# A change to a kernel

A Trainium2 kernel in raw Bass for eight cores. Each change is traced through the code before it is run; then its result is given, and at the end why.

## The inputs

The reference program's inputs, by name, type and shape, before any split over the cores:

~~~text
L0_attn_x: float32 [8, 2048, 1024]
L0_attn_fwd_a_logit: float32 [1024]
L0_attn_fwd_Wx: float32 [1024, 1024]
L0_attn_fwd_bx: float32 [1024]
L0_attn_fwd_Wgx: float32 [1024, 1024]
L0_attn_fwd_bgx: float32 [1024]
L0_attn_fwd_Wga: float32 [1024, 1024]
L0_attn_fwd_bga: float32 [1024]
L0_attn_fwd_Wo: float32 [1024, 1024]
L0_attn_fwd_bo: float32 [1024]
L0_attn_bwd_a_logit: float32 [1024]
L0_attn_bwd_Wx: float32 [1024, 1024]
L0_attn_bwd_bx: float32 [1024]
L0_attn_bwd_Wgx: float32 [1024, 1024]
L0_attn_bwd_bgx: float32 [1024]
L0_attn_bwd_Wga: float32 [1024, 1024]
L0_attn_bwd_bga: float32 [1024]
L0_attn_bwd_Wo: float32 [1024, 1024]
L0_attn_bwd_bo: float32 [1024]
L0_attn_ld_W: float32 [1024, 1024]
L0_attn_ld_b: float32 [1024]
L0_ffn_weights: float32 [1024, 1024]
L0_ffn_scale: float32 [1024]
L0_ffn_bias: float32 [1024]
~~~

## The kernel

This version passes the check below.

~~~python
import numpy as np
import concourse.bass as bass
import concourse.mybir as mybir
from concourse.bass_utils import run_bass_kernel_spmd
F32 = mybir.dt.float32
BF16 = mybir.dt.bfloat16
AF = mybir.ActivationFunctionType
ALU = mybir.AluOpType
D = 1024
S = 2048
B = 8
CH = 8
NT = 4
EPS = 1e-5
VEC_NAMES = ["af", "ab", "bxf", "bxb", "bgxf", "bgxb", "bgaf", "bgab",
             "bof", "bob"]
VCOL = {n: i * 8 for i, n in enumerate(VEC_NAMES)}
W_NAMES = ["Wxf", "Wxb", "Wgxf", "Wgxb", "Wgaf", "Wgab", "Wof", "Wob", "Wld", "Wffn"]
PLAN = []
for q in range(4):
    PLAN += [("L", 4 * q), ("L", 4 * q + 1), ("L", 4 * q + 2)]
    if q < 3:
        PLAN += [("T", 4 * q, 0), ("L", 4 * q + 3)]
        for g in range(4):
            PLAN += [("W", q + 1, 2 * g), ("T", 4 * q + g, 1), ("W", q + 1, 2 * g + 1), ("F", 4 * q + g)]
            PLAN += [("T", 4 * q + g + 1, 0)] * (g < 3)
LAST = list(range(12, 16))
PLAN += [("F", 12), ("T", 13, None), ("L", 15), ("T", 14, None), ("F", 13), ("F", 14), ("F", 15)]
TAIL = PLAN.index(("L", 12))
PLAN_ACT = list(PLAN)
for i in range(1, len(PLAN)):
    if PLAN[i][0] == "T" and PLAN[i][1] < 12 and PLAN[i - 1][0] != "L":
        PLAN_ACT[i - 1], PLAN_ACT[i] = PLAN[i], PLAN[i - 1]
XORD = [(q, 0) for q in range(3)] + [(q, c) for q in range(3) for c in range(1, 4)] + [(3, c) for c in range(4)]
def build_program():
    nc = bass.Bass("TRN2", target_bir_lowering=False)
    x_hbm = nc.dram_tensor("x", [128, 4 * 4096], F32, kind="ExternalInput")
    xt_hbm = nc.dram_tensor("xt", [S, D], F32, kind="ExternalInput")
    rows_hbm = nc.dram_tensor("rows", [3, D], F32, kind="ExternalInput")
    w_hbm = {}
    for wn in W_NAMES:
        w_hbm[wn] = nc.dram_tensor(wn, [128, CH * D], F32, kind="ExternalInput")
    vecs_hbm = nc.dram_tensor("vecs", [128, 8 * len(VEC_NAMES)], F32, kind="ExternalInput")
    out_hbm = nc.dram_tensor("out", [S, D], F32, kind="ExternalOutput")
    A1 = nc.alloc_sbuf_tensor("A1", [128, 16384], BF16)
    A2 = nc.alloc_sbuf_tensor("A2", [128, 16384], BF16)
    A3 = nc.alloc_sbuf_tensor("A3", [128, 16384], BF16)
    A4 = nc.alloc_sbuf_tensor("A4", [128, 16384], BF16)
    A5 = nc.alloc_sbuf_tensor("A5", [128, 16384], BF16)
    SL = nc.alloc_sbuf_tensor("SL", [128, 4096], BF16)
    WO = nc.alloc_sbuf_tensor("WO", [128, 16384], BF16)
    ldb_sb = nc.alloc_sbuf_tensor("ldb_sb", [128, 1024], F32)
    unit_sb = nc.alloc_sbuf_tensor("unit_sb", [128, 128], BF16)
    wt_sb = nc.alloc_sbuf_tensor("wt_sb", [128, 512], F32)
    stat_sb = nc.alloc_sbuf_tensor("stat_sb", [128, 2 * 16 * 5], F32)
    vecs_sb = nc.alloc_sbuf_tensor("vecs_sb", [128, 8 * len(VEC_NAMES)], F32)
    dvec_sb = nc.alloc_sbuf_tensor("dvec_sb", [128, 48], F32)
    half_sb = nc.alloc_sbuf_tensor("half_sb", [128, 8], F32)
    ps = nc.alloc_psum_tensor("ps", [128, 4096], F32)
    def f32v(arena, byte_off, n):
        return arena.ap()[:, byte_off // 2: byte_off // 2 + 2 * n].bitcast(F32)
    def vcol(nm, o):
        return vecs_sb[:, VCOL[nm] + o: VCOL[nm] + o + 1]
    def bank(b, n=1):
        return ps.ap()[:, b * 512:(b + n) * 512]
    def wtile(base_ap, o, k):
        return base_ap[:, o * 1024 + k * 128: o * 1024 + (k + 1) * 128]
    def slab(wn, o):
        return w_hbm[wn].ap()[:, o * 1024:(o + 1) * 1024]
    def pair(ap2):
        return ap2.rearrange("p (c t) -> p c t", c=2)
    eps_ap = dvec_sb[:, 40:41]
    xp_ap = [f32v(A5, 4096 * i, 1024) for i in range(8)]
    xg3 = A1.ap().rearrange("p (k t) -> p k t", k=CH)
    gx_ap = [f32v(A4, 0, 2048), f32v(A5, 0, 2048)]
    ga_ap = [f32v(A4, 8192, 2048), f32v(A5, 8192, 2048)]
    ab_ap = [f32v(A4, 16384, 2048), f32v(A5, 16384, 2048)]
    slab_ap = [SL.ap()[:, i * 1024:(i + 1) * 1024] for i in range(4)]
    wof, wob = WO.ap()[:, 0:8192], WO.ap()[:, 8192:16384]
    wld = A3.ap()[:, 0:8192]
    def part(q, o):
        return f32v(WO, (8 * q + o) * 2048, 512) if q < 2 else f32v(A4, 16384 + o * 2048, 512)
    def wst(k):
        return f32v(A3, k * 4096, 1024)
    def rowslab(base, k):
        return base[:, k * 1024:(k + 1) * 1024]
    def wsg(k):
        return (A4 if k < 4 else A5).ap()[:, 12288 + (k % 4) * 1024: 12288 + (k % 4 + 1) * 1024]
    def xf(i):
        return f32v(SL, (i % 2) * 4096, 1024) if i in (2, 3) else f32v(A4, (i % 2) * 4096, 1024)
    def g2(k):
        return A5.ap()[:, k * 512:(k + 1) * 512]
    def xr(t):
        return f32v(A4, 8192 + (t % 4) * 4096, 1024)
    def x1(t):
        base = A5.ap()[:, 4096:8192] if t < 12 else A2.ap()[:, 0:4096]
        return base[:, (t % 4) * 1024:(t % 4 + 1) * 1024]
    def x1t(q):
        base = A5.ap()[:, 8192:12288] if q < 3 else A2.ap()[:, 4096:8192]
        return base.rearrange("p (k t) -> p k t", k=CH)
    def ff(t):
        if t >= 12:
            return f32v(A1, (t - 12) * 4096, 1024)
        return f32v(SL, (t % 4) * 4096, 1024) if t % 4 < 2 else f32v(A3, 8192 + (t % 4) * 4096, 1024)
    fsc_row, fbi_row = f32v(A3, 24576, 1024), f32v(A3, 28672, 1024)
    def stat(norm, t, j):
        c = (norm * 16 + t) * 5 + j
        return stat_sb[:, c:c + 1]
    def pair_stat(j):
        return stat_sb[:, 150 + j:156 + j:5]
    def tokens(hbm, t):
        return hbm.ap()[t * 128:(t + 1) * 128, :]
    TILES = [it for it in PLAN if it[0] in ("L", "F")]
    def tile_pair(it):
        return bank(4 + 2 * (TILES.index(it) % 2), 2)
    def half(ap, h):
        return ap[:, h * 512:(h + 1) * 512]
    def turn_bank(t, h):
        return bank(3) if t < 12 else bank(2 * (t % 2), 2)
    def wbank(q, o):
        return bank(o if q == 0 else (8 * q + o) % 3)
    sem = nc.alloc_semaphore
    d_vecs = sem("d_vecs")
    d_xp = [sem(f"d_xp{i}") for i in range(8)]
    d_xp0b = sem("d_xp0b")
    d_wx = [sem(f"d_wx{i}") for i in range(16)]
    d_slab = [sem(f"d_slab{i}") for i in range(4)]
    d_wo = [sem(f"d_wo{i}") for i in range(16)]
    d_wld = [sem(f"d_wld{i}") for i in range(8)]
    d_wt = sem("d_wt")
    d_xf = [sem(f"d_xf{i}") for i in range(4)]
    d_xr = [sem(f"d_xr{i}") for i in range(4)]
    d_rows = [sem(f"d_rows{i}") for i in range(3)]
    d_out = [sem(f"d_out{i}") for i in range(4)]
    d_last = [sem(f"d_last{i}") for i in range(len(LAST))]
    s_const = sem("s_const")
    s_ae = sem("s_ae")
    s_dvec = sem("s_dvec")
    s_warm = sem("s_warm")
    s_gelu = sem("s_gelu")
    s_wx = sem("s_wx")
    s_part = sem("s_part")
    s_part_dve = sem("s_part_dve")
    s_part_act = sem("s_part_act")
    s_p2 = sem("s_p2")
    s_xb = sem("s_xb")
    s_gx = sem("s_gx")
    s_ga = sem("s_ga")
    s_sig = sem("s_sig")
    s_a = sem("s_a")
    s_asq = sem("s_asq")
    s_t = sem("s_t")
    s_gxx = sem("s_gxx")
    s_xin = sem("s_xin")
    s_scan = sem("s_scan")
    s_sgn = sem("s_sgn")
    s_rows = sem("s_rows")
    s_wo = sem("s_wo")
    s_u = sem("s_u")
    s_g2 = sem("s_g2")
    s_xx = sem("s_xx")
    s_ld = sem("s_ld")
    s_r1 = sem("s_r1")
    s_sq1 = sem("s_sq1")
    s_m1 = sem("s_m1")
    s_var1 = sem("s_var1")
    s_ln1 = sem("s_ln1")
    s_rstd1 = sem("s_rstd1")
    s_x1 = sem("s_x1")
    s_unit = sem("s_unit")
    s_turn = sem("s_turn")
    s_x1t = sem("s_x1t")
    s_turn_end = sem("s_turn_end")
    s_x1t_end = sem("s_x1t_end")
    s_ff = sem("s_ff")
    s_fs = sem("s_fs")
    s_fb = sem("s_fb")
    s_rl = sem("s_rl")
    s_r2 = sem("s_r2")
    s_sq2 = sem("s_sq2")
    s_m2 = sem("s_m2")
    s_var2 = sem("s_var2")
    s_ln2 = sem("s_ln2")
    s_rstd2 = sem("s_rstd2")
    s_nm2 = sem("s_nm2")
    s_o = sem("s_o")
    s_mean_end = sem("s_mean_end")
    s_nm14 = sem("s_nm14")
    s_o14 = sem("s_o14")
    s_o_dve = sem("s_o_dve")
    s_ff15 = sem("s_ff15")
    s_fs15 = sem("s_fs15")
    s_fb15 = sem("s_fb15")
    s_rl15 = sem("s_rl15")
    s_r15 = sem("s_r15")
    s_sq15 = sem("s_sq15")
    s_m15 = sem("s_m15")
    s_var_end = sem("s_var_end")
    s_ln_end = sem("s_ln_end")
    s_rstd_end = sem("s_rstd_end")
    s_o15 = sem("s_o15")
    def store(e, t):
        e.wait_ge(s_o, t + 1)
        e.dma_start(tokens(out_hbm, t), ff(t)).then_inc(d_out[t % 4], 16)
    def load_xf(e, i):
        if i in (2, 3):
            e.wait_ge(s_gx, 16)
            e.wait_ge(s_ga, 16)
        if i >= 4:
            e.wait_ge(s_u, 2 * i - 6 if i < 6 else 2 * i - 2)
        e.dma_start(xf(i), x_hbm.ap()[:, i * 1024:(i + 1) * 1024]).then_inc(d_xf[i if i < 4 else i % 2], 16)
    def load_xr(e, t):
        e.dma_start(xr(t), tokens(xt_hbm, t)).then_inc(d_xr[t % 4], 16)
    def sync_program(e):
        def load_x(j):
            q, c = XORD[j]
            n = 4 * q + c
            e.dma_start(xp_ap[j % 8], x_hbm.ap()[:, n * 1024:(n + 1) * 1024]).then_inc(d_xp[j % 8], 16)
        def load_wx(k):
            e.dma_start(wst(k), slab("Wxf", k)).then_inc(d_wx[k], 16)
        x0 = x_hbm.ap()[:, 0:1024]
        e.dma_start(xp_ap[0][:, 0:512], x0[:, 0:512]).then_inc(d_xp[0], 16)
        load_wx(0)
        e.dma_start(xp_ap[0][:, 512:1024], x0[:, 512:1024]).then_inc(d_xp0b, 16)
        load_wx(1)
        load_x(1)
        load_x(2)
        for j in range(3, 6):
            load_wx(2 * j - 4)
            load_x(j)
            load_wx(2 * j - 3)
        for j in range(6, 16):
            if j >= 8:
                e.wait_ge(s_gelu, j - 6)
            load_x(j)
        e.dma_start(ldb_sb[:], row(0)).then_inc(d_rows[0], 16)
        for n in range(16):
            if n > 0:
                e.wait_ge(s_sgn, n)
            e.dma_start(wt_sb[:], w_hbm["Wffn"].ap()[:, n * 512:(n + 1) * 512]).then_inc(d_wt, 16)
        e.wait_ge(s_scan, 15)
        for i in range(4):
            load_xf(e, i)
        load_xr(e, 0)
        e.wait_ge(d_wld[4], 16)
        for t in range(1, 4):
            load_xr(e, t)
        load_xf(e, 4)
        load_xf(e, 5)
        e.wait_ge(s_gxx, 16)
        e.dma_start(fsc_row, row(1)).then_inc(d_rows[1], 16)
        e.dma_start(fbi_row, row(2)).then_inc(d_rows[2], 16)
        for t in range(16):
            e.wait_ge(s_x1, t + 1)
            if t < 12:
                load_xr(e, t + 4)
            if t % 4 == 3:
                for i in range(t + 3, min(t + 7, 16)):
                    load_xf(e, i)
        for t, s_applied, n in ((12, s_o_dve, 1), (13, s_o_dve, 2), (15, s_o15, 1), (14, s_o14, 1)):
            e.wait_ge(s_applied, n)
            e.dma_start(tokens(out_hbm, t), ff(t)).then_inc(d_last[t - LAST[0]], 16)
        for i in range(len(LAST)):
            e.wait_ge(d_last[i], 16)
    def row(j):
        return bass.AP(rows_hbm, j * D, [[0, 128], [1, D]])
    def gpsimd_program(e):
        e.memset(unit_sb[:], 1.0).then_inc(s_unit, 1)
        e.wait_ge(s_unit, 1)
        e.affine_select(out=unit_sb[:], in_=unit_sb[:], pattern=[[1, 128]], compare_op=ALU.is_equal, fill=0.0,
                        base=0, channel_multiplier=-1).then_inc(s_unit, 1)
        for oc in range(CH):
            e.wait_ge(s_xb, 17 + oc)
            e.dma_start(A4.ap()[:, 8192 + oc * 1024: 8192 + (oc + 1) * 1024], slab("Wxb", oc)
                        ).then_inc(d_wx[8 + oc], 16)
        for n in range(16):
            o = n % CH
            names = ("Wgxf", "Wgaf") if n < 8 else ("Wgxb", "Wgab")
            if n >= 2:
                e.wait_ge(s_gx, n - 1)
            e.dma_start(slab_ap[n % 2], slab(names[0], o)).then_inc(d_slab[n % 2], 16)
            if n >= 2:
                e.wait_ge(s_ga, n - 1)
            e.dma_start(slab_ap[2 + n % 2], slab(names[1], o)).then_inc(d_slab[2 + n % 2], 16)
            if n == 0:
                e.wait_ge(s_xb, 16)
            e.dma_start(WO.ap()[:, n * 1024:(n + 1) * 1024], slab("Wof" if n < 8 else "Wob", o)
                        ).then_inc(d_wo[n], 16)
        e.wait_ge(s_ga, 16)
        e.wait_ge(s_gxx, 12)
        for k in range(CH):
            e.dma_start(rowslab(wld, k), slab("Wld", k)).then_inc(d_wld[k], 16)
        for t in range(LAST[0]):
            store(e, t)
        for i in range(4):
            e.wait_ge(d_out[i], 48)
    def tensor_program(e):
        def fwd(q, o, k):
            return e.matmul(bank(o), A4.ap()[:, k * 1024 + o * 128: k * 1024 + (o + 1) * 128],
                            A1.ap()[:, k * 2048 + q * 512: k * 2048 + (q + 1) * 512],
                            start=k == 0 or (k == 2 and q < 3), stop=k == CH - 1 or (k == 1 and q < 3))
        def part_out(n, o):
            e.wait_ge(s_part_act if o % 2 else s_part_dve, 4 * n + o // 2 + 1)
        for k in range(2):
            e.wait_ge(s_gelu, k + 1)
            e.wait_ge(s_wx, k + 1)
            for o in range(CH):
                mm = fwd(0, o, k)
                if k == 1:
                    mm.then_inc(s_part, 1)
        for q in range(1, 3):
            e.wait_ge(s_gelu, q + 2)
            for o in range(CH):
                part_out(q - 1, o)
                fwd(q, o, 0)
                fwd(q, o, 1).then_inc(s_part, 1)
        for k in range(2, CH):
            e.wait_ge(s_gelu, 4 + k // 2)
            e.wait_ge(s_wx, k + 1)
            for o in range(CH):
                if k == 2:
                    part_out(2, o)
                mm = fwd(0, o, k)
                if k == CH - 1:
                    mm.then_inc(s_p2, 1)
        for k in range(2, 6):
            e.wait_ge(s_gelu, 7 + k // 2)
            for o in range(4):
                if k == 2:
                    e.wait_ge(s_xb, o + 1)
                fwd(1, o, k)
        e.wait_ge(s_gelu, 10)
        for o in range(CH):
            if o >= 4:
                e.wait_ge(s_xb, o + 1)
            for k in range(6 if o < 4 else 2, CH):
                mm = fwd(1, o, k)
            mm.then_inc(s_p2, 1)
        for q in range(2, 4):
            for o in range(CH):
                e.wait_ge(s_xb, 8 * (q - 1) + o + 1)
                for k in range(2 if q == 2 else 0, CH):
                    if o == 0 and k % 2 == 0:
                        e.wait_ge(s_gelu, (10 if q == 2 else 14) + k // 2)
                    mm = fwd(q, o, k)
                mm.then_inc(s_p2, 1)
        for o in range(CH):
            e.wait_ge(d_wx[8 + o], 16)
            for q in range(4):
                u = 32 + 4 * o + q
                e.wait_ge(s_xb, u - 7)
                for k in range(CH):
                    mm = e.matmul(bank(u % 8), wtile(A4.ap()[:, 8192:16384], o, k),
                                  A1.ap()[:, k * 2048 + q * 512: k * 2048 + (q + 1) * 512],
                                  start=k == 0, stop=k == CH - 1)
                mm.then_inc(s_p2, 1)
        for n in range(16):
            xb = A2 if n < CH else A3
            for g in range(2):
                if n == 0:
                    e.wait_ge(s_xb, 60 + 4 * g)
                else:
                    e.wait_ge(s_sig, 2 * (n - 1) + g + 1)
                e.wait_ge(d_slab[2 * g + n % 2], 16 * (n // 2 + 1))
                for k in range(CH):
                    for t in range(NT):
                        mm = e.matmul(bank(4 * g + t), slab_ap[2 * g + n % 2][:, k * 128:(k + 1) * 128],
                                      xb.ap()[:, k * 2048 + t * 512: k * 2048 + (t + 1) * 512],
                                      start=k == 0, stop=k == CH - 1)
                mm.then_inc(s_ga if g else s_gx, 1)
        def hcol(arena, q, k):
            return arena.ap()[:, k * 2048 + q * 512: k * 2048 + (q + 1) * 512]
        e.wait_ge(s_scan, 8)
        for o in range(CH):
            e.wait_ge(s_sig, 31 + o // 4)
            e.wait_ge(d_wo[o], 16)
            for k in range(CH):
                e.matmul(bank(o), wtile(wof, o, k), hcol(A1, 0, k), start=k == 0, stop=False)
        for o in range(CH):
            e.wait_ge(d_wo[8 + o], 16)
            for k in range(CH):
                if o == 0:
                    e.wait_ge(s_scan, 8 + k + 1)
                mm = e.matmul(bank(o), wtile(wob, o, k), hcol(A2, 0, k), start=False, stop=k == CH - 1)
            mm.then_inc(s_wo, 1)
        def pair_free(it):
            i = TILES.index(it)
            if i < 2:
                e.wait_ge(s_g2, 6 + 2 * i)
            else:
                before = TILES[i - 2]
                e.wait_ge(s_r1 if before[0] == "L" else s_fs, before[1] + 1)
        def tile_matmuls(it, lhs, rhs, k):
            for h in range(2):
                mm = e.matmul(tile_pair(it)[:, h * 512:(h + 1) * 512], lhs, rhs[:, h * 512:(h + 1) * 512],
                              start=k == 0, stop=k == CH - 1)
            return mm
        def turn_whole(t):
            e.wait_ge(s_x1, t + 1)
            if t < 14:
                e.wait_ge(s_g2, 32)
                e.wait_ge(s_x1t, 24)
            else:
                e.wait_ge(s_x1t_end, t - 13)
            for k in range(CH):
                mm = e.matmul(turn_bank(t, None)[:, k * 128:(k + 1) * 128], x1(t)[:, k * 128:(k + 1) * 128],
                              unit_sb[:], start=True, stop=True)
            mm.then_inc(s_turn_end, 1)
        for it in PLAN:
            if it[0] == "W":
                q, o = it[1], it[2]
                e.wait_ge(s_g2, 8 * q + o - 2 if (q, o) >= (1, 3) else 3)
                for k in range(CH):
                    e.matmul(wbank(q, o), wtile(wof, o, k), hcol(A1, q, k), start=k == 0, stop=False)
                for k in range(CH):
                    mm = e.matmul(wbank(q, o), wtile(wob, o, k), hcol(A2, q, k), start=False, stop=k == CH - 1)
                mm.then_inc(s_wo, 1)
            elif it[0] == "L":
                t = it[1]
                q, c = t // 4, (t % 4) * 128
                pair_free(it)
                for k in range(CH):
                    if c == 0:
                        e.wait_ge(s_g2, 8 * q + k + 1)
                    if t == 0:
                        e.wait_ge(d_wld[k], 16)
                    mm = tile_matmuls(it, g2(k)[:, c:c + 128], rowslab(wld, k), k)
                    if t == 14 and k == 3:
                        turn_whole(12)
                mm.then_inc(s_ld, 1)
            elif it[0] == "T":
                t, h = it[1], it[2]
                n = 2 * t + (h or 0)
                if it == ("T", 0, 0):
                    e.wait_ge(s_unit, 2)
                    e.wait_ge(s_g2, 4)
                if t >= 12:
                    turn_whole(t)
                    continue
                if h == 0:
                    e.wait_ge(s_x1, t + 1)
                if 0 < n < 24:
                    e.wait_ge(s_x1t, n)
                for k in range(4 * h, 4 * h + 4):
                    c = k - 4 * h
                    mm = e.matmul(turn_bank(t, h)[:, c * 128:(c + 1) * 128], x1(t)[:, k * 128:(k + 1) * 128],
                                  unit_sb[:], start=True, stop=True)
                mm.then_inc(s_turn, 1)
            else:
                t = it[1]
                q, c = t // 4, (t % 4) * 128
                pair_free(it)
                if t < 12:
                    e.wait_ge(s_x1t, 2 * t + 2)
                else:
                    e.wait_ge(s_x1t_end, t - 11)
                if t == 0:
                    e.wait_ge(s_sgn, 16)
                if t < 15:
                    for k in range(CH):
                        mm = tile_matmuls(it, x1t(q)[:, k, c:c + 128], wsg(k), k)
                        if t == 14 and k == 3:
                            turn_whole(15)
                    mm.then_inc(s_ff, 1)
                else:
                    for h in range(2):
                        for k in range(CH):
                            mm = e.matmul(half(tile_pair(it), h), x1t(q)[:, k, c:c + 128], half(wsg(k), h),
                                          start=k == 0, stop=k == CH - 1)
                        mm.then_inc(s_ff15, 1)
    def scalar_program(e):
        e.dma_start(vecs_sb[:], vecs_hbm.ap()).then_inc(d_vecs, 16)
        e.wait_ge(s_const, 3)
        e.activation(dvec_sb[:, 43:44], dvec_sb[:, 42:43], AF.Gelu_apprx_tanh).then_inc(s_warm, 1)
        e.wait_ge(d_xp[0], 16)
        e.activation(xg3[:, 0, 0:512], xp_ap[0][:, 0:512], AF.Gelu_apprx_tanh).then_inc(s_gelu, 1)
        e.wait_ge(d_xp0b, 16)
        e.activation(xg3[:, 1, 0:512], xp_ap[0][:, 512:1024], AF.Gelu_apprx_tanh).then_inc(s_gelu, 1)
        def part_away(q, o):
            e.wait_ge(s_part, 8 * q + o + 1)
            e.activation(part(q, o), bank(o), AF.Identity).then_inc(s_part_act, 1)
        for j in range(1, 16):
            if j <= 3:
                part_away(j - 1, 1)
                part_away(j - 1, 3)
            q, c = XORD[j][0], 2 * XORD[j][1]
            e.wait_ge(d_xp[j % 8], 16 * (j // 8 + 1))
            e.activation(xg3[:, c:c + 2, q * 512:(q + 1) * 512], pair(xp_ap[j % 8]), AF.Gelu_apprx_tanh
                         ).then_inc(s_gelu, 1)
            if j <= 3:
                part_away(j - 1, 5)
                part_away(j - 1, 7)
        e.wait_ge(d_vecs, 16)
        e.activation(dvec_sb[:, 0:8], vecs_sb[:, VCOL["af"]:VCOL["af"] + 8], AF.Sigmoid).then_inc(s_ae, 1)
        e.activation(dvec_sb[:, 8:16], vecs_sb[:, VCOL["ab"]:VCOL["ab"] + 8], AF.Sigmoid).then_inc(s_ae, 1)
        for n in range(16):
            o, p = n % CH, n % 2
            e.wait_ge(s_gx, n + 1)
            if n >= 2:
                e.wait_ge(s_scan, n - 1)
            e.activation(gx_ap[p], bank(0, 4), AF.Sigmoid, bias=vcol("bgxf" if n < CH else "bgxb", o)
                         ).then_inc(s_sig, 1)
            e.wait_ge(s_ga, n + 1)
            e.activation(ga_ap[p], bank(4, 4), AF.Sigmoid, bias=vcol("bgaf" if n < CH else "bgab", o)
                         ).then_inc(s_sig, 1)
            e.wait_ge(s_a, n + 1)
            e.activation(ga_ap[p], ab_ap[p], AF.Square).then_inc(s_asq, 1)
            e.wait_ge(s_asq, n + 1)
            e.activation(ga_ap[p], ga_ap[p], AF.Sqrt, bias=1.0, scale=-1.0).then_inc(s_t, 1)
        def gelu_u(q, o):
            if q > 0 and o == 0:
                e.wait_ge(s_ld, 4 * q)
            e.wait_ge(s_u, 8 * q + o + 1)
            e.activation(g2(o), wbank(q, o), AF.Gelu_apprx_tanh, bias=dvec_sb[:, 16 + o:17 + o]
                         ).then_inc(s_g2, 1)
        def turned(t, h):
            e.wait_ge(s_turn, 2 * t + h + 1)
            if h == 0 and t >= 4:
                e.wait_ge(s_ff, t - 3)
            e.activation(x1t(t // 4)[:, 4 * h:4 * h + 4, (t % 4) * 128:(t % 4 + 1) * 128],
                         turn_bank(t, h).rearrange("p (k t) -> p k t", k=4), AF.Identity).then_inc(s_x1t, 1)
        def turned_end(t):
            e.wait_ge(s_turn_end, t - 11)
            e.activation(x1t(3)[:, :, (t % 4) * 128:(t % 4 + 1) * 128],
                         turn_bank(t, None).rearrange("p (k t) -> p k t", k=CH), AF.Identity).then_inc(s_x1t_end, 1)
        def square1(t):
            e.wait_ge(s_r1, t + 1)
            if 4 <= t < 12:
                e.wait_ge(s_sq2, t - 3)
            if t >= 12:
                e.wait_ge(s_wo, 32)
            e.activation(x1(t), xr(t), AF.Square, scale=1.0 / 32, accum_out=stat(0, t, 1)).then_inc(s_sq1, 1)
        def rstd1(t):
            e.wait_ge(s_var1, t + 1)
            e.activation(stat(0, t, 4), stat(0, t, 3), AF.Ln, bias=eps_ap, scale=-1.0).then_inc(s_ln1, 1)
            e.wait_ge(s_ln1, t + 1)
            e.activation(stat(0, t, 4), stat(0, t, 4), AF.Exp, scale=-0.5).then_inc(s_rstd1, 1)
        def relu(t):
            e.wait_ge(s_fb, t + 1)
            e.activation(ff(t), ff(t), AF.Relu).then_inc(s_rl, 1)
        def relu15(h):
            e.wait_ge(s_fb15, h + 1)
            e.activation(half(ff(15), h), half(ff(15), h), AF.Relu).then_inc(s_rl15, 1)
        def square15(h):
            e.wait_ge(s_r15, h + 1)
            e.activation(half(x1(15), h), half(ff(15), h), AF.Square, bias=dvec_sb[:, 41:42], scale=1.0 / 32,
                         accum_out=half_sb[:, 2 + h:3 + h]).then_inc(s_sq15, 1)
        def rstd_end():
            e.wait_ge(s_var_end, 2)
            e.activation(pair_stat(4), pair_stat(3), AF.Ln, bias=eps_ap, scale=-1.0).then_inc(s_ln_end, 1)
            e.wait_ge(s_ln_end, 1)
            e.activation(pair_stat(4), pair_stat(4), AF.Exp, scale=-0.5).then_inc(s_rstd_end, 1)
        def square2(t):
            e.wait_ge(s_r2, t + 1)
            e.activation(x1(t), ff(t), AF.Square, bias=dvec_sb[:, 41:42], scale=1.0 / 32,
                         accum_out=stat(1, t, 1)).then_inc(s_sq2, 1)
        def rstd2(t):
            e.wait_ge(s_var2, t + 1)
            e.activation(stat(1, t, 4), stat(1, t, 3), AF.Ln, bias=eps_ap, scale=-1.0).then_inc(s_ln2, 1)
            e.wait_ge(s_ln2, t + 1)
            e.activation(stat(1, t, 4), stat(1, t, 4), AF.Exp, scale=-0.5).then_inc(s_rstd2, 1)
        def apply2(t):
            if t == 14:
                e.wait_ge(s_nm14, 1)
            else:
                e.wait_ge(s_nm2, t + 1)
            e.activation(ff(t), ff(t), AF.Identity, bias=stat(1, t, 2), scale=stat(1, t, 4)
                         ).then_inc(s_o14 if t == 14 else s_o, 1)
        for o in range(CH):
            gelu_u(0, o)
        owed = None
        for it in PLAN_ACT[:TAIL]:
            t = it[1]
            if it[0] == "W":
                q, o = it[1], it[2]
                gelu_u(q, o)
                if owed is not None:
                    square2(owed)
                    owed = None
                if o == 7:
                    for i in range(4 * q - 4, 4 * q - 1):
                        rstd2(i)
            elif it[0] == "T":
                if t < 12:
                    turned(t, it[2])
            elif it[0] == "L":
                square1(t)
                if owed is not None:
                    square2(owed)
                    owed = None
                if t >= 4 and t % 4 < 2:
                    apply2(t - 3)
                rstd1(t)
                if t >= 4 and t % 4 == 2:
                    rstd2(t - 3)
                if t in (7, 11):
                    apply2(t - 4)
            else:
                if t % 4 == 3:
                    apply2(t - 3)
                relu(t)
                owed = t
        square1(12)
        rstd1(12)
        square2(11)
        apply2(9)
        turned_end(12)
        square1(13)
        rstd1(13)
        square1(14)
        rstd2(11)
        rstd1(14)
        apply2(10)
        turned_end(13)
        apply2(11)
        relu(12)
        turned_end(14)
        square1(15)
        rstd1(15)
        square2(12)
        rstd2(12)
        turned_end(15)
        relu(13)
        square2(13)
        relu(14)
        rstd2(13)
        relu15(0)
        relu15(1)
        square2(14)
        square15(0)
        square15(1)
        rstd_end()
        apply2(14)
    def vector_program(e):
        e.memset(eps_ap, EPS).then_inc(s_const, 1)
        e.memset(dvec_sb[:, 41:42], -100.0 / 32).then_inc(s_const, 1)
        e.memset(dvec_sb[:, 42:43], 0.0).then_inc(s_const, 1)
        def cast(k):
            e.wait_ge(d_wx[k], 16)
            e.tensor_copy(A4.ap()[:, k * 1024:(k + 1) * 1024], wst(k)).then_inc(s_wx, 1)
        def part_away(q, o):
            e.wait_ge(s_part, 8 * q + o + 1)
            e.tensor_copy(part(q, o), bank(o)).then_inc(s_part_dve, 1)
        cast(0)
        cast(1)
        for q in range(3):
            for o in range(0, CH, 2):
                part_away(q, o)
            if q == 1:
                cast(2)
        for k in range(3, CH):
            cast(k)
        e.wait_ge(d_vecs, 16)
        e.tensor_add(dvec_sb[:, 16:24], vecs_sb[:, VCOL["bof"]:VCOL["bof"] + 8],
                     vecs_sb[:, VCOL["bob"]:VCOL["bob"] + 8]).then_inc(s_dvec, 1)
        e.wait_ge(s_dvec, 1)
        e.tensor_scalar_mul(dvec_sb[:, 16:24], dvec_sb[:, 16:24], 0.5).then_inc(s_dvec, 1)
        e.wait_ge(s_dvec, 2)
        e.wait_ge(s_const, 3)
        e.wait_ge(s_wx, CH)
        e.wait_ge(s_part_dve, 12)
        e.wait_ge(s_part_act, 12)
        for u in range(64):
            if u < 32:
                xb, q, o, bias = A2, u // 8, u % 8, "bxf"
            else:
                xb, q, o, bias = A3, u % 4, (u - 32) // 4, "bxb"
            e.wait_ge(s_p2, u + 1)
            xq = xb.ap()[:, o * 2048 + q * 512: o * 2048 + (q + 1) * 512]
            if u < 24:
                e.scalar_tensor_tensor(xq, bank(u % 8), vcol(bias, o), part(q, o), ALU.add, ALU.add).then_inc(s_xb, 1)
            else:
                e.tensor_scalar_add(xq, bank(u % 8), vcol(bias, o)).then_inc(s_xb, 1)
        e.wait_ge(s_xb, 64)
        e.wait_ge(s_ae, 2)
        for n in range(16):
            d, o, p = n // CH, n % CH, n % 2
            e.wait_ge(s_sig, 2 * n + 2)
            if n >= 2:
                e.wait_ge(s_scan, n - 1)
            e.tensor_single_scalar(ab_ap[p], ga_ap[p], dvec_sb[:, 8 * d + o: 8 * d + o + 1], ALU.mult
                                   ).then_inc(s_a, 1)
            e.tensor_mul(gx_ap[p], gx_ap[p], (A2 if d == 0 else A3).ap()[:, o * 2048:(o + 1) * 2048]
                         ).then_inc(s_gxx, 1)
            e.wait_ge(d_wt, 16 * (n + 1))
            e.tensor_scalar(wsg(n // 2)[:, (n % 2) * 512:(n % 2 + 1) * 512], wt_sb[:], 0.0, 0.5,
                            ALU.is_ge, ALU.subtract).then_inc(s_sgn, 1)
            e.wait_ge(s_gxx, n + 1)
            e.wait_ge(s_t, n + 1)
            e.tensor_mul(gx_ap[p], gx_ap[p], ga_ap[p]).then_inc(s_xin, 1)
            e.wait_ge(s_xin, n + 1)
            hv = (A1 if d == 0 else A2).ap()[:, o * 2048:(o + 1) * 2048]
            if d == 0:
                e.tensor_tensor_scan(hv, ab_ap[p], gx_ap[p], 0.0, ALU.mult, ALU.add).then_inc(s_scan, 1)
            else:
                e.tensor_tensor_scan(hv[:, ::-1], ab_ap[p][:, ::-1], gx_ap[p][:, ::-1], 0.0,
                                     ALU.mult, ALU.add).then_inc(s_scan, 1)
        def mix(q, o):
            i = 4 * q + o // 2
            e.wait_ge(s_wo, 8 * q + o + 1)
            e.wait_ge(d_xf[i if i < 4 else i % 2], 16 if i < 4 else 16 * (i // 2))
            b = wbank(q, o)
            e.scalar_tensor_tensor(b, b, 0.5, xf(i)[:, (o % 2) * 512:(o % 2 + 1) * 512], ALU.mult, ALU.add
                                   ).then_inc(s_u, 1)
        def residual(t):
            e.wait_ge(d_xr[t % 4], 16 * (t // 4 + 1))
            e.scalar_tensor_tensor(xr(t), xr(t), 2.0, ldb_sb[:], ALU.mult, ALU.add).then_inc(s_xx, 1)
        def res1(t):
            e.wait_ge(s_xx, t + 1)
            e.wait_ge(s_ld, t + 1)
            e.scalar_tensor_tensor(xr(t), tile_pair(("L", t)), 1.0, xr(t), ALU.mult, ALU.add,
                                   accum_out=stat(0, t, 0)).then_inc(s_r1, 1)
        def mean1(t):
            e.wait_ge(s_r1, t + 1)
            e.tensor_scalar_mul(stat(0, t, 2), stat(0, t, 0), 1.0 / D).then_inc(s_m1, 1)
        def var1(t):
            e.wait_ge(s_sq1, t + 1)
            e.wait_ge(s_m1, t + 1)
            e.scalar_tensor_tensor(stat(0, t, 3), stat(0, t, 2), stat(0, t, 2), stat(0, t, 1),
                                   ALU.mult, ALU.subtract).then_inc(s_var1, 1)
        def apply1(t):
            e.wait_ge(s_rstd1, t + 1)
            e.tensor_scalar(x1(t), xr(t), stat(0, t, 2), stat(0, t, 4), ALU.subtract, ALU.mult).then_inc(s_x1, 1)
        def scaled(t):
            e.wait_ge(s_ff, t + 1)
            if 4 <= t < 12:
                e.wait_ge(d_out[t % 4], 16 * (t // 4))
            e.tensor_tensor(ff(t), tile_pair(("F", t)), fsc_row, ALU.mult).then_inc(s_fs, 1)
        def biased(t):
            e.wait_ge(s_fs, t + 1)
            e.tensor_tensor(ff(t), ff(t), fbi_row, ALU.add).then_inc(s_fb, 1)
        def res2(t):
            e.wait_ge(s_rl, t + 1)
            e.scalar_tensor_tensor(ff(t), ff(t), 200.0, x1(t), ALU.min, ALU.add, accum_out=stat(1, t, 0)
                                   ).then_inc(s_r2, 1)
        def mean2(t):
            e.wait_ge(s_r2, t + 1)
            e.tensor_scalar(stat(1, t, 2), stat(1, t, 0), 1.0 / D, -100.0, ALU.mult, ALU.add).then_inc(s_m2, 1)
            if t in (12, 13):
                e.wait_ge(s_m2, t + 1)
                e.tensor_scalar_mul(stat(1, t, 0), stat(1, t, 0), 1.0 / D).then_inc(s_mean_end, 1)
        def var2(t):
            e.wait_ge(s_sq2, t + 1)
            e.wait_ge(s_m2, t + 1)
            e.scalar_tensor_tensor(stat(1, t, 3), stat(1, t, 2), stat(1, t, 2), stat(1, t, 1),
                                   ALU.mult, ALU.subtract).then_inc(s_var2, 1)
        def nmean2(t):
            e.wait_ge(s_rstd2, t + 1)
            e.scalar_tensor_tensor(stat(1, t, 2), stat(1, t, 0), -1.0 / D, stat(1, t, 4), ALU.mult, ALU.mult
                                   ).then_inc(s_nm2, 1)
        def rows_ready():
            e.wait_ge(d_rows[1], 16)
            e.tensor_scalar_mul(fsc_row, fsc_row, 2.0).then_inc(s_rows, 1)
            e.wait_ge(d_rows[2], 16)
            e.tensor_scalar_add(fbi_row, fbi_row, 100.0).then_inc(s_rows, 1)
            e.wait_ge(s_rows, 2)
        for o in range(CH):
            mix(0, o)
        e.wait_ge(d_rows[0], 16)
        residual(0)
        owed = None
        for it in PLAN[:TAIL]:
            t = it[1]
            if it[0] == "W":
                q, o = it[1], it[2]
                mix(q, o)
                if owed is not None:
                    res2(owed)
                    mean2(owed)
                    owed = None
                if o % 2 == 1:
                    residual(4 * q + o // 2)
                if o == 7:
                    for i in range(4 * q - 4, 4 * q - 1):
                        var2(i)
            elif it[0] == "L":
                res1(t)
                if t % 4 > 0:
                    apply1(t - 1)
                if owed is not None:
                    res2(owed)
                    mean2(owed)
                    owed = None
                if t >= 4 and t % 4 == 1:
                    var2(t - 2)
                mean1(t)
                if t < 3:
                    residual(t + 1)
                var1(t)
                if t % 4 == 3:
                    if t >= 4:
                        nmean2(t - 4)
                    apply1(t)
                if t == 3:
                    rows_ready()
            elif it[0] == "F":
                scaled(t)
                if t % 4 == 3:
                    for i in range(t - 3, t):
                        nmean2(i)
                biased(t)
                owed = t
        def apply2(t, n):
            e.wait_ge(s_rstd2, t + 1)
            e.wait_ge(s_mean_end, n)
            e.tensor_scalar(ff(t), ff(t), stat(1, t, 0), stat(1, t, 4), ALU.subtract, ALU.mult).then_inc(s_o_dve, 1)
        def scaled15(h):
            e.wait_ge(s_ff15, h + 1)
            e.tensor_tensor(half(ff(15), h), half(tile_pair(("F", 15)), h), half(fsc_row, h), ALU.mult
                            ).then_inc(s_fs15, 1)
        def biased15(h):
            e.wait_ge(s_fs15, h + 1)
            e.tensor_tensor(half(ff(15), h), half(ff(15), h), half(fbi_row, h), ALU.add).then_inc(s_fb15, 1)
        def res15(h):
            e.wait_ge(s_rl15, h + 1)
            e.scalar_tensor_tensor(half(ff(15), h), half(ff(15), h), 200.0, half(x1(15), h), ALU.min, ALU.add,
                                   accum_out=half_sb[:, h:h + 1]).then_inc(s_r15, 1)
        res1(12)
        mean1(12)
        res2(11)
        mean2(11)
        var1(12)
        apply1(12)
        res1(13)
        mean1(13)
        var2(11)
        var1(13)
        res1(14)
        apply1(13)
        mean1(14)
        var1(14)
        scaled(12)
        apply1(14)
        nmean2(11)
        biased(12)
        res1(15)
        mean1(15)
        res2(12)
        var1(15)
        mean2(12)
        apply1(15)
        scaled(13)
        var2(12)
        biased(13)
        apply2(12, 1)
        scaled(14)
        res2(13)
        mean2(13)
        biased(14)
        var2(13)
        scaled15(0)
        biased15(0)
        scaled15(1)
        biased15(1)
        res2(14)
        mean2(14)
        res15(0)
        res15(1)
        e.wait_ge(s_r15, 2)
        e.tensor_scalar(stat(1, 15, 0), half_sb[:, 0:1], half_sb[:, 1:2], 1.0 / D, ALU.add, ALU.mult
                        ).then_inc(s_m15, 1)
        apply2(13, 2)
        e.wait_ge(s_m15, 1)
        e.tensor_scalar_add(stat(1, 15, 2), stat(1, 15, 0), -100.0).then_inc(s_m15, 1)
        e.wait_ge(s_sq2, 15)
        e.wait_ge(s_m2, 15)
        e.scalar_tensor_tensor(stat(1, 14, 3), stat(1, 14, 2), stat(1, 14, 2), stat(1, 14, 1),
                               ALU.mult, ALU.subtract).then_inc(s_var_end, 1)
        e.wait_ge(s_m15, 2)
        e.tensor_tensor(half_sb[:, 4:5], stat(1, 15, 2), stat(1, 15, 2), ALU.mult).then_inc(s_m15, 1)
        e.wait_ge(s_m15, 3)
        e.wait_ge(s_sq15, 2)
        e.scalar_tensor_tensor(stat(1, 15, 3), half_sb[:, 4:5], half_sb[:, 2:3], half_sb[:, 3:4],
                               ALU.subtract, ALU.subtract).then_inc(s_var_end, 1)
        e.wait_ge(s_rstd_end, 1)
        e.scalar_tensor_tensor(stat(1, 14, 2), stat(1, 14, 0), -1.0 / D, stat(1, 14, 4), ALU.mult, ALU.mult
                               ).then_inc(s_nm14, 1)
        e.tensor_scalar(ff(15), ff(15), stat(1, 15, 0), stat(1, 15, 4), ALU.subtract, ALU.mult).then_inc(s_o15, 1)
    with nc.Block() as block:
        @block.tensor
        def _(e):
            tensor_program(e)
        @block.vector
        def _(e):
            vector_program(e)
        @block.scalar
        def _(e):
            scalar_program(e)
        @block.sync
        def _(e):
            sync_program(e)
        @block.gpsimd
        def _(e):
            gpsimd_program(e)
    nc.finalize()
    return nc
_NC_CACHE = {}
def _blocked(w):
    return np.ascontiguousarray(
        w.reshape(8, 128, 8, 128).transpose(1, 2, 0, 3).reshape(128, 8192))
def _by_rows(w):
    return np.ascontiguousarray(w.reshape(8, 128, 1024).transpose(1, 0, 2).reshape(128, 8192))
def kernel(L0_attn_x, L0_attn_fwd_a_logit, L0_attn_fwd_Wx, L0_attn_fwd_bx,
           L0_attn_fwd_Wgx, L0_attn_fwd_bgx, L0_attn_fwd_Wga, L0_attn_fwd_bga,
           L0_attn_fwd_Wo, L0_attn_fwd_bo, L0_attn_bwd_a_logit, L0_attn_bwd_Wx,
           L0_attn_bwd_bx, L0_attn_bwd_Wgx, L0_attn_bwd_bgx, L0_attn_bwd_Wga,
           L0_attn_bwd_bga, L0_attn_bwd_Wo, L0_attn_bwd_bo, L0_attn_ld_W,
           L0_attn_ld_b, L0_ffn_weights, L0_ffn_scale, L0_ffn_bias):
    x = np.asarray(L0_attn_x, dtype=np.float32)
    assert x.shape == (B, S, D)
    if "nc" not in _NC_CACHE:
        _NC_CACHE["nc"] = build_program()
    nc = _NC_CACHE["nc"]
    wmap = {
        "Wxf": _by_rows(np.asarray(L0_attn_fwd_Wx, np.float32)),
        "Wxb": _blocked(np.asarray(L0_attn_bwd_Wx, np.float32)),
        "Wgxf": _blocked(np.asarray(L0_attn_fwd_Wgx, np.float32)),
        "Wgxb": _blocked(np.asarray(L0_attn_bwd_Wgx, np.float32)),
        "Wgaf": _blocked(np.asarray(L0_attn_fwd_Wga, np.float32)),
        "Wgab": _blocked(np.asarray(L0_attn_bwd_Wga, np.float32)),
        "Wof": _blocked(np.asarray(L0_attn_fwd_Wo, np.float32)),
        "Wob": _blocked(np.asarray(L0_attn_bwd_Wo, np.float32)),
        "Wld": _by_rows(np.asarray(L0_attn_ld_W, np.float32)),
        "Wffn": _by_rows(np.ascontiguousarray(np.asarray(L0_ffn_weights, np.float32).T)),
    }
    vecs = np.zeros((128, 8 * len(VEC_NAMES)), np.float32)
    rows = np.stack([np.asarray(v, np.float32) for v in (L0_attn_ld_b, L0_ffn_scale, L0_ffn_bias)])
    vv = {
        "af": L0_attn_fwd_a_logit, "ab": L0_attn_bwd_a_logit,
        "bxf": L0_attn_fwd_bx, "bxb": L0_attn_bwd_bx,
        "bgxf": L0_attn_fwd_bgx, "bgxb": L0_attn_bwd_bgx,
        "bgaf": L0_attn_fwd_bga, "bgab": L0_attn_bwd_bga,
        "bof": L0_attn_fwd_bo, "bob": L0_attn_bwd_bo,
    }
    for nm, v in vv.items():
        vecs[:, VCOL[nm]:VCOL[nm] + 8] = np.asarray(v, np.float32).reshape(8, 128).T
    in_maps = []
    for b in range(B):
        m = {"x": np.ascontiguousarray(x[b].reshape(4, 512, 8, 128).transpose(3, 0, 2, 1).reshape(128, 16384)),
             "xt": x[b], "rows": rows, "vecs": vecs}
        m.update(wmap)
        in_maps.append(m)
    res = run_bass_kernel_spmd(nc, in_maps, core_ids=list(range(B)))
    out = np.empty((B, S, D), np.float32)
    for b in range(B):
        out[b] = np.asarray(res.results[b]["out"]).reshape(S, D)
    return out
~~~

## The check

Each version is built for the chip and then run in the instruction-level simulator with its race detector on. The run must end, and the outputs must be finite and agree with the reference within bounds. A version can fail by a data race, a semaphore race, a deadlock, NaN or inf, wrong values, a read of memory that it has not written, or a refusal by the build. The simulator fills memory that was never written with NaN and refuses most reads of bytes that still belong to an earlier tile.

## Change 1, to the kernel above

~~~diff
--- before.py
+++ after.py
@@ -31,7 +31,7 @@
 for i in range(1, len(PLAN)):
     if PLAN[i][0] == "T" and PLAN[i][1] < 12 and PLAN[i - 1][0] != "L":
         PLAN_ACT[i - 1], PLAN_ACT[i] = PLAN[i], PLAN[i - 1]
-XORD = [(q, 0) for q in range(3)] + [(q, c) for q in range(3) for c in range(1, 4)] + [(3, c) for c in range(4)]
+XORD = [(q, 0) for q in range(4)] + [(q, c) for q in range(4) for c in range(1, 4)]
 def build_program():
     nc = bass.Bass("TRN2", target_bir_lowering=False)
     x_hbm = nc.dram_tensor("x", [128, 4 * 4096], F32, kind="ExternalInput")
@@ -79,7 +79,11 @@
     wof, wob = WO.ap()[:, 0:8192], WO.ap()[:, 8192:16384]
     wld = A3.ap()[:, 0:8192]
     def part(q, o):
-        return f32v(WO, (8 * q + o) * 2048, 512) if q < 2 else f32v(A4, 16384 + o * 2048, 512)
+        if q < 2:
+            return f32v(WO, (8 * q + o) * 2048, 512)
+        if q == 2:
+            return f32v(A4, 16384 + o * 2048, 512)
+        return f32v(SL, o * 2048, 512) if o < 4 else f32v(A3, (o - 4) * 2048, 512)
     def wst(k):
         return f32v(A3, k * 4096, 1024)
     def rowslab(base, k):
@@ -140,6 +144,7 @@
     s_gelu = sem("s_gelu")
     s_wx = sem("s_wx")
     s_part = sem("s_part")
+    s_zero = sem("s_zero")
     s_part_dve = sem("s_part_dve")
     s_part_act = sem("s_part_act")
     s_p2 = sem("s_p2")
@@ -225,11 +230,15 @@
         load_wx(1)
         load_x(1)
         load_x(2)
-        for j in range(3, 6):
-            load_wx(2 * j - 4)
+        load_wx(2)
+        load_x(3)
+        load_wx(3)
+        load_x(4)
+        for j in range(5, 7):
+            load_wx(2 * j - 6)
             load_x(j)
-            load_wx(2 * j - 3)
-        for j in range(6, 16):
+            load_wx(2 * j - 5)
+        for j in range(7, 16):
             if j >= 8:
                 e.wait_ge(s_gelu, j - 6)
             load_x(j)
@@ -276,14 +285,14 @@
         for n in range(16):
             o = n % CH
             names = ("Wgxf", "Wgaf") if n < 8 else ("Wgxb", "Wgab")
+            if n == 0:
+                e.wait_ge(s_xb, 32)
             if n >= 2:
                 e.wait_ge(s_gx, n - 1)
             e.dma_start(slab_ap[n % 2], slab(names[0], o)).then_inc(d_slab[n % 2], 16)
             if n >= 2:
                 e.wait_ge(s_ga, n - 1)
             e.dma_start(slab_ap[2 + n % 2], slab(names[1], o)).then_inc(d_slab[2 + n % 2], 16)
-            if n == 0:
-                e.wait_ge(s_xb, 16)
             e.dma_start(WO.ap()[:, n * 1024:(n + 1) * 1024], slab("Wof" if n < 8 else "Wob", o)
                         ).then_inc(d_wo[n], 16)
         e.wait_ge(s_ga, 16)
@@ -298,9 +307,14 @@
         def fwd(q, o, k):
             return e.matmul(bank(o), A4.ap()[:, k * 1024 + o * 128: k * 1024 + (o + 1) * 128],
                             A1.ap()[:, k * 2048 + q * 512: k * 2048 + (q + 1) * 512],
-                            start=k == 0 or (k == 2 and q < 3), stop=k == CH - 1 or (k == 1 and q < 3))
+                            start=k == 0 or k == 2, stop=k == CH - 1 or k == 1)
         def part_out(n, o):
             e.wait_ge(s_part_act if o % 2 else s_part_dve, 4 * n + o // 2 + 1)
+        def idle_product(start, b):
+            e.matmul(bank(b), WO.ap()[:, 0:128], WO.ap()[:, 0:512], start=start, stop=start)
+        e.wait_ge(s_zero, 1)
+        for i in range(15):
+            idle_product(True, 7)
         for k in range(2):
             e.wait_ge(s_gelu, k + 1)
             e.wait_ge(s_wx, k + 1)
@@ -308,28 +322,31 @@
                 mm = fwd(0, o, k)
                 if k == 1:
                     mm.then_inc(s_part, 1)
-        for q in range(1, 3):
+            if k == 0:
+                for o in range(CH):
+                    idle_product(False, o)
+        for q in range(1, 4):
             e.wait_ge(s_gelu, q + 2)
             for o in range(CH):
                 part_out(q - 1, o)
                 fwd(q, o, 0)
                 fwd(q, o, 1).then_inc(s_part, 1)
         for k in range(2, CH):
-            e.wait_ge(s_gelu, 4 + k // 2)
+            e.wait_ge(s_gelu, 5 + k // 2)
             e.wait_ge(s_wx, k + 1)
             for o in range(CH):
                 if k == 2:
-                    part_out(2, o)
+                    part_out(3, o)
                 mm = fwd(0, o, k)
                 if k == CH - 1:
                     mm.then_inc(s_p2, 1)
         for k in range(2, 6):
-            e.wait_ge(s_gelu, 7 + k // 2)
+            e.wait_ge(s_gelu, 8 + k // 2)
             for o in range(4):
                 if k == 2:
                     e.wait_ge(s_xb, o + 1)
                 fwd(1, o, k)
-        e.wait_ge(s_gelu, 10)
+        e.wait_ge(s_gelu, 11)
         for o in range(CH):
             if o >= 4:
                 e.wait_ge(s_xb, o + 1)
@@ -339,9 +356,9 @@
         for q in range(2, 4):
             for o in range(CH):
                 e.wait_ge(s_xb, 8 * (q - 1) + o + 1)
-                for k in range(2 if q == 2 else 0, CH):
+                for k in range(2, CH):
                     if o == 0 and k % 2 == 0:
-                        e.wait_ge(s_gelu, (10 if q == 2 else 14) + k // 2)
+                        e.wait_ge(s_gelu, 3 * q + 5 + k // 2)
                     mm = fwd(q, o, k)
                 mm.then_inc(s_p2, 1)
         for o in range(CH):
@@ -480,14 +497,14 @@
             e.wait_ge(s_part, 8 * q + o + 1)
             e.activation(part(q, o), bank(o), AF.Identity).then_inc(s_part_act, 1)
         for j in range(1, 16):
-            if j <= 3:
+            if j <= 4:
                 part_away(j - 1, 1)
                 part_away(j - 1, 3)
             q, c = XORD[j][0], 2 * XORD[j][1]
             e.wait_ge(d_xp[j % 8], 16 * (j // 8 + 1))
             e.activation(xg3[:, c:c + 2, q * 512:(q + 1) * 512], pair(xp_ap[j % 8]), AF.Gelu_apprx_tanh
                          ).then_inc(s_gelu, 1)
-            if j <= 3:
+            if j <= 4:
                 part_away(j - 1, 5)
                 part_away(j - 1, 7)
         e.wait_ge(d_vecs, 16)
@@ -632,6 +649,7 @@
         rstd_end()
         apply2(14)
     def vector_program(e):
+        e.memset(WO.ap()[:, 0:512], 0.0).then_inc(s_zero, 1)
         e.memset(eps_ap, EPS).then_inc(s_const, 1)
         e.memset(dvec_sb[:, 41:42], -100.0 / 32).then_inc(s_const, 1)
         e.memset(dvec_sb[:, 42:43], 0.0).then_inc(s_const, 1)
@@ -643,12 +661,12 @@
             e.tensor_copy(part(q, o), bank(o)).then_inc(s_part_dve, 1)
         cast(0)
         cast(1)
-        for q in range(3):
+        for q in range(4):
             for o in range(0, CH, 2):
                 part_away(q, o)
-            if q == 1:
-                cast(2)
-        for k in range(3, CH):
+            if q in (1, 2):
+                cast(q + 1)
+        for k in range(4, CH):
             cast(k)
         e.wait_ge(d_vecs, 16)
         e.tensor_add(dvec_sb[:, 16:24], vecs_sb[:, VCOL["bof"]:VCOL["bof"] + 8],
@@ -658,8 +676,8 @@
         e.wait_ge(s_dvec, 2)
         e.wait_ge(s_const, 3)
         e.wait_ge(s_wx, CH)
-        e.wait_ge(s_part_dve, 12)
-        e.wait_ge(s_part_act, 12)
+        e.wait_ge(s_part_dve, 16)
+        e.wait_ge(s_part_act, 16)
         for u in range(64):
             if u < 32:
                 xb, q, o, bias = A2, u // 8, u % 8, "bxf"
@@ -667,7 +685,9 @@
                 xb, q, o, bias = A3, u % 4, (u - 32) // 4, "bxb"
             e.wait_ge(s_p2, u + 1)
             xq = xb.ap()[:, o * 2048 + q * 512: o * 2048 + (q + 1) * 512]
-            if u < 24:
+            if u == 32:
+                e.wait_ge(s_xb, 32)
+            if u < 32:
                 e.scalar_tensor_tensor(xq, bank(u % 8), vcol(bias, o), part(q, o), ALU.add, ALU.add).then_inc(s_xb, 1)
             else:
                 e.tensor_scalar_add(xq, bank(u % 8), vcol(bias, o)).then_inc(s_xb, 1)
~~~

### Trace

1. The hunks, in order.
- `XORD`: all four quarters' chunk 0 first, then chunks 1 to 3 of each quarter.
- `part`: a q=3 branch, in SL for o<4 and in A3 for o>=4.
- New semaphore `s_zero`.
- `sync_program`: the interleave of `load_wx` and `load_x` changes.
- `gpsimd_program`: `e.wait_ge(s_xb, 32)` before the first slab replaces `s_xb` 16 before the first WO load.
- `fwd`: start at k 0 and 2, stop at 1 and 7, for all q.
- `idle_product` reads WO[:, 0:512] and writes bank 7 (15 times) and banks 0 to 7.
- PE loops: phase one covers q=1..3; the `s_gelu` constants move; q=3 starts at k=2.
- ScalarE: `part_away` up to j=4.
- VectorE: memset of WO, q in range(4), casts 2 and 3 moved, waits of 16, a wait at u==32, `scalar_tensor_tensor` for u<32.

2. Do the new `s_gelu` counts match the new order? j=0 gives two increments, and each later j one, so item j is done at j+2. (q,0) sits at j=q, done at q+2: the wait `q + 2` matches for q=1,2,3. (q,c) with c>=1 sits at j=3+3q+c, done at 5+3q+c. For q=0 the wait is 5+k//2: k=2 gives 6, k=6 gives 8. For q=1 it is 8+k//2, then 11 for c=3. For q=2, 3*2+5+c=11+c. For q=3, 14+c, at most 17, and j=15 gives 17. Every constant agrees.

3. Are all x and weight loads still issued, and are their buffers free? `load_wx` runs 0,1, then 2,3, then 4,5 at j=5 and 6,7 at j=6. `load_x` runs 1 to 6 and then 7 to 15, with item 0 in two halves. j=7 is the first use of buffer 7. j=8 waits `s_gelu` 2, which both halves of item 0 have given; j=15 waits 9, which is item 7. `d_xp[j % 8]` is awaited at 16 or 32, as its increments arrive; item 8 can only be issued after item 0's first half was awaited.

4. Does part(3,o) in SL fit and stay free? o=3 ends at byte 8192, which is all of SL (4096 bf16). The first other writer of SL is the slab DMA, now behind `s_xb` 32; the increments come from VectorE alone, in u order, so 32 means u=24..27 have read. n=1 has no wait of its own on this, but follows the n=0 wait on the same sequencer. The WO loads needed u<16, which 32 covers.

5. Does that later wait close a cycle? Pool first does its Wxb loads, awaiting `s_xb` 17+oc, at most 24. u<32 uses only the forward weights through `s_wx`, so 32 is reached without any slab or Wxb. PE needs slabs only at n=0, after all this. No cycle.

6. part(3,4..7) takes A3 bytes 0 to 8191, which is where `wst(0)` and `wst(1)` were staged. Could ScalarE write part(3,5) over an unread staging tile? It waits `s_part` 30. PE gets there only past `e.wait_ge(s_wx, k + 1)` for k=0 and 1, so casts 0 and 1 have completed and their DMAs before them. `wst(2)` starts at byte 8192, so loads and casts still going do not touch it.

7. A3's next writers are the backward projections: u=32 (q=0,o=0) writes elements 0..511, bytes 0..1023, inside part(3,4). That was read at u=28. `if u == 32: e.wait_ge(s_xb, 32)` waits for completion of u=31, and u=33 onward are issued after that wait.

8. Do the partial counts agree? Each of VectorE and ScalarE evacuates four per quarter: 16 each after q=3. `part_out(3, o)` waits 12+o//2+1; o=0 gives 13, o=7 gives 16 on `s_part_act`. ScalarE's order is 1,3,5,7 and VectorE's 0,2,4,6, so the n-th increment is the right bank. `s_part` reaches 32, and part_away(3,7) awaits 32. VectorE waits both at 16 before reading any part.

9. Phase-one progress: at j=4 ScalarE waits `s_part` 26 before Gelu 4. PE at q=3 needs `s_gelu` 5, given by item 3, and part_out(2,0) and (2,1); ScalarE's part_away(2,*) came at j=3. VectorE does cast(3) after q=2 and before part_away(3,0): that needs only the load `d_wx[3]`, issued with no wait. PE's k=3 awaits `s_wx` 4, and casts 4..7 follow. No stall is closed.

10. PSUM groups for q=3. k=0 starts and k=1 stops in bank o, with part_out(2,o) waited first. Later q=3, k=2 starts afresh in bank o after `s_xb` 17+o, so u=16+o has read it. k=7 stops and raises `s_p2`. u=24..31 then adds the bias and part(3,o): the sum has products 0..1 from the part and 2..7 from the bank. Each term appears once.

11. Are the idle products harmless? Operands are WO[:, 0:128] and WO[:, 0:512], bf16, written by `e.memset(WO.ap()[:, 0:512], 0.0)`, and PE waits `s_zero` 1. The output is [128,512], one bank. The 15 into bank 7 have start and stop; fwd(0,7,0) then starts that bank again. After k=0 there is one product per bank with start=False: fwd(0,o,0) has just started bank o, its bits are set over all columns, and zero is added. The group continues at k=1 with start=False. Values are unchanged, and no NaN enters.

12. When are the zeros overwritten? part(0,0) is WO bytes 0..2047, elements 0..1023, written by VectorE after `s_part` 1. That increment sits on fwd(0,0,1), behind all idle products in PE order, and the tensor engine page of the Trainium skill states that matmuls start and complete in program order. So those reads are over. part(0,1) begins at element 1024, clear of the zeros. No other engine touches banks 0 to 7 before `s_part`.

13. Is the new `scalar_tensor_tensor` for u=24..31 legal? It has one PSUM input (the bank), one SBUF fp32 tensor, a [128,1] scalar from SBUF, and a bf16 output in A2; all start at partition 0. The Trainium skill's PSUM page allows VectorE one PSUM tensor input, and this keeps to it. `vcol("bxf")` is loaded by then, by the `d_vecs` wait before the loop.

14. The remaining neighbours: A4 bytes 16384 up hold part(2,o), read at u=16+o, and Pool's Wxb load waits 17+o. A1 is only filled in another order; its next writers, the scans, follow `s_xb` 64. A5's sign weights and gate buffers come after all Gelus by the same chain. `s_zero` is one more semaphore among about 150.

15. Weighing: counts, lifetimes, accumulation groups and progress all close. The riskiest new access is part(3,4..7) in A3 against the staged weights and u=32's write, closed by the `s_wx` wait ahead of `s_part` and by `e.wait_ge(s_xb, 32)` at u==32. Next comes the zeroed WO strip, closed by the order of PE up to `s_part`. The forecast is that the version passes.

Verdict before the run: it passes the check (chance of passing: 92 in 100).

### Result

The version passed the check. It also gave the right result on a Trainium2 chip.

## Why change 1 passed

A near version failed with a data race:

~~~text
RaceCondition: Single-core race (core 0)
WRITE(A3) without proper synchronization with prior op READ(A3) which is DVE instruction #59, but this WRITE is only synchronized with DVE instructions through #55.
Prior Instruction I-3261 : DVE TensorScalarPtr out=[dt.bfloat16@A2_set+9728:[[16384, 128], [1, 512]]] in=[dt.float32@ps_set+2048:[[4096, 128], [1, 512]], dt.float32@vecs_sb_set+20:[[80, 128], [1, 1]], dt.float32@A3_set:[[8192, 128], [1, 512]]] op0=AluOpType.add reverse0=False op1=AluOpType.add reverse1=False apply_transpose=False is_tensor_scalar_addr=False is_scalar_tensor_tensor=True is_tensor_tensor_scan=False negate_second_output=False  update:S[s_xb]++1
[cut]
~~~

From that version to this one:

~~~diff
--- before.py
+++ after.py
@@ -686,4 +686,6 @@
             e.wait_ge(s_p2, u + 1)
             xq = xb.ap()[:, o * 2048 + q * 512: o * 2048 + (q + 1) * 512]
+            if u == 32:
+                e.wait_ge(s_xb, 32)
             if u < 32:
                 e.scalar_tensor_tensor(xq, bank(u % 8), vcol(bias, o), part(q, o), ALU.add, ALU.add).then_inc(s_xb, 1)
~~~

The change puts part(3,4..7) at A3 bytes 0 to 8191, exactly where the backward projections u=32 to 39 write. `e.wait_ge(s_xb, 32)` at `u == 32` makes all 32 forward results complete first.

The near version lacks only that wait. Its message names the prior read: A2+9728 is o=4, q=3, PSUM+2048 is bank 4 and A3 offset 0 is part(3,4), hence u=28, DVE #59. The cut message does not print the write; it is likely u=32, the first later write of A3 by VectorE.

"Only synchronized … through #55" fits that. #55 is u=24, and PE waits `e.wait_ge(s_xb, u - 7)`, 25 at u=32, which vouches only for u=24. `s_p2` carries that to VectorE, so u=25 to 31 stay unordered.

The rule comes from the message: the detector does not take VectorE's issue order as ordering a later write after an earlier read. The Trainium skill warns of same-engine read-after-write on VectorE. The near version on a chip is not run. In the passing kernel before the change no part lay in A3.

The trace in hindsight. Step 7 decided it: it pairs u=32's bytes 0..1023 with part(3,4), read at u=28, and closes the pair by the wait for 32, the very line that the near version lacks.

A false step. Step 1 says "casts 2 and 3 moved": cast(2) stays after quarter 1 and cast(3) still follows quarter 2; only the code of cast(3) moves into the quarter loop, and the evacuations of the new quarter 3 come between it and cast(4). Nothing rested on it; step 9 places cast(3) correctly.

The other counts recount: `s_gelu` up to 17, 16 evacuations on each engine, `s_part` 32, and the zero strip inside part(0,0). The chip result, printed as right, settles that the idle zero products leave the values unharmed there. No step rested on left-out lines.

To carry over. When a change parks partial results in a buffer that the same VectorE loop later overwrites, find the wait that covers the last read: a wait inherited through PE for freeing a PSUM bank may reach only an earlier instruction, here u=24 instead of u=31.
